# A change to a kernel

A Trainium2 kernel in raw Bass. Each change is traced through the code before it is run; then its result is given, and at the end why.

## The inputs

From the reference program:

~~~python
kernel_name = 'mk_gps_d1_gnn_r32_3e2af1'
~~~

The reference program's inputs, by name, type and shape:

~~~text
x: float32 [3125, 256]
src: int32 [50000]
dst: int32 [50000]
edge_type_8: int32 [50000]
L0_gnn_basis: float32 [4, 256, 256]
L0_gnn_comp: float32 [8, 4]
L0_gnn_loop_w: float32 [256, 256]
L0_gnn_h_bias: float32 [256]
L0_gnn_ln_gamma: float32 [256]
L0_gnn_ln_beta: float32 [256]
L0_mix_W_qk: float32 [2, 256, 256]
L0_mix_b_qk: float32 [2, 256]
L0_mix_W_v: float32 [256, 256]
L0_mix_b_v: float32 [256]
L0_mix_gamma: float32 [256]
L0_mix_beta: float32 [256]
L0_ffn_router_w: float32 [32, 256]
L0_ffn_router_b: float32 [32]
L0_ffn_W1: float32 [32, 256, 64]
L0_ffn_b1: float32 [32, 64]
L0_ffn_W2: float32 [32, 64, 256]
L0_ffn_b2: float32 [32, 256]
~~~

## The kernel

This version passes the check below. Parts that the changes do not touch are left out, as marked.

~~~python
from contextlib import ExitStack
import concourse.bass as bass
from concourse import mybir
from concourse.bass import ds
P = 128
N, D, E = 3125, 256, 50000
R, B, X, H = 8, 4, 32, 64
KD = D // P
NT = -(-N // P)
LAST = N - (NT - 1) * P
NPAD = NT * P
WIN = 36
PAIR = 2
OCT = 8
NOCT = -(-E // (P * OCT))
ETAB = (NOCT + 1) * OCT
ROWG = 4
WROW = ROWG // PAIR
NWIN = ETAB // PAIR
TQ = 4
PAIRS = (NT - 1) // 2
MAXO = PAIRS // 2
CHAIN0 = MAXO + 2 + PAIRS + 3
STARTS = [23, 24, 25, 26, 27, 28, 29, 30, 31, 32, 34, 35, 37, 38, 39, 40, 42, 43, 44, 45, 46, 47, 48]
INLINE = len(STARTS)
STEP = {q: t for t, q in enumerate(STARTS)}
NPAIR = NT + X - 1
BIG = 3.0e38
GROUPS, GT = 5, NT // 5
GA = 3
EPS = 1e-5
FT = 4
ROW = 2 * D + 1
RANK0 = 512 // X * X
ROUND = float(3 << 22)
# ... lines 36 to 38 left out
ALU = mybir.AluOpType
ACT = mybir.ActivationFunctionType
AX = mybir.AxisListType
F32, BF16 = mybir.dt.float32, mybir.dt.bfloat16
I32, U32 = mybir.dt.int32, mybir.dt.uint32
def rows(t):
    return P if t < NT - 1 else LAST
def pairs_within(g):
    return [w for w in range(PAIRS + 1) if min(2 * w + 1, NT - 1) // GT == g]
def runs_of_reach():
    seen, q = [], CHAIN0
    while q < NOCT:
        n = 1
        while q + n < NOCT and q + n in STEP:
            n += 1
        seen.append((q - CHAIN0, n, sum(s <= q for s in STARTS)))
        q += n
    return seen
class Tally:
    def __init__(self, sem, at=0):
        self.sem, self.at = sem, at
    def mark(self, instruction, by=1):
        instruction.then_inc(self.sem, by)
        self.at += by
        return self.at
def gps_layer(nc, x, src_t, type_t, dst_t, dst_rows, basis, comp, loop_w, h_bias, ln_gamma, ln_beta,
              w_qk, b_qk, w_v, b_v, bn_gamma, bn_beta, router_w, router_b, w1_t, b1_t, w2_t, out):
    with ExitStack() as ctx:
        def sb(name, shape, dt=F32):
            return ctx.enter_context(nc.sbuf_tensor(name, shape, dt))
        def sem(name):
            return ctx.enter_context(nc.semaphore(name))
        xn_d = nc.dram_tensor("xn_d", [N, D], F32).ap()
        bounds_d = nc.dram_tensor("bounds_d", [2, NWIN], I32).ap()
        rows_d = nc.dram_tensor("rows_d", [N, 2 * D], F32).ap()
        acc_raw = sb("acc_raw", [P, KD * B * NPAD])
        acc = acc_raw[:, :].rearrange("p (c n) -> p c n", n=NPAD)
        both = sb("both", [P, NT * ROW])
        xn_raw = both[:, 0:NT * (D + 1)]
        xn = xn_raw.rearrange("p (t f) -> p t f", f=D + 1)
        xnt = both[:, NT * (D + 1):NT * ROW].rearrange("p (k n) -> p k n", n=NPAD)
# ... lines 80 to 97 left out
        wk = wk_et[:, 0:KD * D].rearrange("p (k f) -> p k f", k=KD)
# ... lines 99 to 106 left out
        before = sb("before", [P, P], BF16)
# ... lines 108 to 128 left out
        top = sb("top", [P, (PAIRS + 1) * KD])
        cols = sb("cols", [P, 8])
        qk_col = sb("qk_col", [P, 2, KD])
# ... lines 132 to 135 left out
        shift3 = sb("shift3", [3, D], BF16)
# ... lines 137 to 164 left out
        ps = [ctx.enter_context(nc.psum_tensor(f"ps{i}", [P, 512], F32)) for i in range(8)]
        ps_edge = ps[0:4]
        ps_mix = ps[4:6]
        ps_sum = ps[6:8]
# ... lines 169 to 172 left out
        weights_loaded = sem("weights_loaded")
# ... lines 174 to 185 left out
        turned = sem("turned")
        xnt_ready = sem("xnt_ready")
        types_loaded = sem("types_loaded")
        wts_made = sem("wts_made")
        wk_loaded = sem("wk_loaded")
        v_own = Tally(sem("v_own"))
# ... lines 192 to 204 left out
        max_mult = sem("max_mult")
        max_done = sem("max_done")
        shift_cols = sem("shift_cols")
        shift_turned = sem("shift_turned")
        shift_ready = sem("shift_ready")
# ... lines 210 to 293 left out
        at = 0
# ... lines 295 to 308 left out
        w1_flat = w1_sb.rearrange("p e k h -> p (e k h)")
        f_w = gath_flat[:, 0:2 * FT * KD * H].rearrange("p (j s h) -> p j s h", j=2, s=FT)
        f_hts = gath_flat[0:H + 1, 2 * FT * KD * H:2 * FT * (KD * H + P)].rearrange("p (j s n) -> p j s n", j=2, n=P)
        NG = NPAIR // FT
        block = ctx.enter_context(nc.Block())
        def edge_schedule(octet):
            for i in range(MAXO):
                octet(i, "max", i)
            q = MAXO
            octet(q, "max_last", None)
            octet(q + 1, "sum_first", None)
            q += 2
            for i in range(PAIRS - 1):
                octet(i + q, "sum", i)
            q += PAIRS - 1
            octet(q, "sum_last", PAIRS - 1)
            octet(q + 1, "small_a", None)
            octet(q + 2, "small_b", None)
            octet(q + 3, "small_c", None)
            assert q + 4 == CHAIN0
            for i in range(CHAIN0, NOCT):
                octet(i, "chain", None)
        def load_x(eng, t, c):
            if t >= 3:
                eng.wait_ge(c.y_made, t - 2)
            eng.dma_start(xr[0:rows(t), t % 3, :], x[t * P:t * P + rows(t), :]).then_inc(c.x_in[t % 3], 16)
        def store_row(eng, t, c):
            eng.wait_ge(c.x2n_made, t + 1)
            eng.dma_start(rows_d[t * P:t * P + rows(t), :], rowbuf[0:rows(t), t % 3, :]).then_inc(c.stored[t % 3], 16)
        def load_first(eng, done):
            eng.dma_start(acc_raw[:, 0:X * KD * H], w1_t).then_inc(done, 16)
            eng.dma_start(b1_sb, b1_t).then_inc(done, 16)
        def load_second(eng, done):
            eng.dma_start(w2_sb, w2_t).then_inc(done, 16)
        def stores_of(j):
            return len(range(j, NT, 3))
        def row_values(eng, row, greatest):
            return nc.values_load_multi_w_load_instructions(row, engines=(eng.engine,), min_val=0, max_val=greatest)[1]
        @block.sync
        def _(sp):
            sp.dma_start(dstr_i[0:ETAB // ROWG, :], dst_rows.rearrange("(r g) e -> r (g e)", g=ROWG)).then_inc(rows_loaded, 16)
            for g in range(GROUPS):
                full = GT if g < GROUPS - 1 else GT - 1
                a = g * GT * P
                if g == GROUPS - 1:
                    sp.wait_ge(pad_zeroed, 1)
                    sp.dma_start(xn[0:LAST, NT - 1, 0:D], x[(NT - 1) * P:N, :]).then_inc(x_loaded[g], 16)
                sp.dma_start(xn[:, g * GT:g * GT + full, 0:D],
                             x[a:a + full * P, :].rearrange("(t p) f -> p t f", p=P)).then_inc(x_loaded[g], 16)
            for g in range(GROUPS):
                full = GT if g < GROUPS - 1 else GT - 1
                a = g * GT * P
                sp.wait_ge(ln_done, g + 1)
                sp.wait_ge(ln_act, (g + 1) * GA)
                sp.dma_start(xn_d[a:a + full * P, :].rearrange("(t p) f -> p t f", p=P),
                             xn[:, g * GT:g * GT + full, 0:D]).then_inc(xn_stored, 16)
            sp.dma_start(xn_d[(NT - 1) * P:N, :], xn[0:LAST, NT - 1, 0:D]).then_inc(xn_stored, 16)
            sp.dma_start(wk[:, :, :], w_qk[1].rearrange("(k p) f -> p k f", p=P)).then_inc(wk_loaded, 16)
            for dst, frm in ((cmat[:, :, 0:D], loop_w.rearrange("(k p) f -> p k f", p=P)),
                             (wq[:, :, :], w_qk[0].rearrange("(k p) f -> p k f", p=P)),
                             (wv[:, :, :], w_v.rearrange("(k p) f -> p k f", p=P)),
                             (rw[:, :], router_w),
                             (rb_row[:, :], router_b.rearrange("(a e) -> a e", a=1)),
                             (bv_bc[:, :], b_v.rearrange("(a f) -> a f", a=1).to_broadcast([P, D])),
                             (gam_bc[:, :], ln_gamma.rearrange("(a f) -> a f", a=1).to_broadcast([P, D]))):
                sp.dma_start(dst, frm).then_inc(weights_loaded, 16)
            with nc.allow_non_contiguous_dma(reason="a few short bias vectors as columns"):
                for dst, frm in ((qk_col[:, 0, :], b_qk[0]), (qk_col[:, 1, :], b_qk[1]), (bn_col[:, 0, :], bn_gamma),
                                 (bn_col[:, 1, :], bn_beta), (hb_col[:, 0, :], h_bias), (hb_col[:, 1, :], ln_beta)):
                    sp.dma_start(dst, frm.rearrange("(k p) -> p k", p=P)).then_inc(weights_loaded, 16)
            def load_basis(m):
                sp.dma_start(basis_sb[m], basis[:, m * P:(m + 1) * P, :].rearrange("b p f -> p b f")).then_inc(basis_loaded[m], 16)
            sp.wait_ge(keyed, NT)
            sp.wait_ge(summed, NT)
            load_basis(0)
            for t in range(3):
                load_x(sp, t, once)
            sp.wait_ge(s_turned, 1)
            sp.wait_ge(lam_mult, 1)
            load_basis(1)
            for t in range(NT):
                if t == NT - 1:
                    sp.wait_ge(once.pre_done, NT)
                    load_first(sp, ffn_loaded)
                store_row(sp, t, once)
                if t + 3 < NT:
                    load_x(sp, t + 3, once)
            load_second(sp, w2_loaded)
            sp.wait_ge(f_stored, 16 * NT)
        @block.gpsimd
        def _(pool):
# ... lines 400 to 425 left out
            g.memset(acc_raw[:, :], 0.0).then_inc(acc_zeroed, 1)
            pool.wait_ge(xn_stored, 16 * (GROUPS + 1))
            pool.wait_ge(tables_loaded, 32)
            pool.wait_ge(rel_ready, 1)
            def octet(q, beside, i):
                for k in range(OCT):
                    pool.wait_ge(multiplied, OCT * q + k + 1)
                    g.indirect_dma_start(gath[:, k, :], None, xn_d,
                                         bass.IndirectOffsetOnAxis(ap=src_i[:, OCT * q + k:OCT * q + k + 1], axis=0)).then_inc(gathered[k], 16)
# ... lines 435 to 437 left out
            with pool.If(redo > 0):
                with pool.Fori(0, NOCT * OCT) as t:
                    pool.wait_ge(slow_step, (2 * NT + 2) * t + 1)
                    g.tensor_copy(idx_st[:, 0:1], src_i[:, ds(t, 1)]).then_inc(slow_idx, 1)
                    pool.wait_ge(slow_idx, t + 1)
                    pool.sem_inc(slow_seen, 1)
# ... lines 444 to 459 left out
                                     f_ys[0:n, t * D:(t + 1) * D], None).then_inc(f_stored, 16)
        @block.scalar
        def _(act):
            s = nc.scalar
            act.dma_start(comp_bc[:, :], comp.rearrange("(a r) b -> a (r b)", a=1).to_broadcast([P, R * B])).then_inc(types_loaded, 16)
            act.dma_start(type_i[:, :], type_t).then_inc(types_loaded, 16)
            act.dma_start(dst_i[:, :], dst_t).then_inc(tables_loaded, 16)
            act.dma_start(src_i[:, :], src_t).then_inc(tables_loaded, 16)
            act.wait_ge(bounds_ready, 1)
            act.dma_start(bounds_d[0, :].rearrange("(r g) -> r g", g=WROW), low[:, :]).then_inc(bounds_stored, 16)
            act.dma_start(bounds_d[1, :].rearrange("(r g) -> r g", g=WROW), span[:, :]).then_inc(bounds_stored, 16)
            act.wait_ge(bounds_stored, 32)
            act.dma_start(base_bc, bounds_d[0:1, :].to_broadcast([P, NWIN])).then_inc(bounds_loaded, 16)
# ... lines 473 to 475 left out
            def xnt_out(w):
                n = 2 * P if w < PAIRS else P
                act.wait_ge(turned, w + 1)
                s.copy(xnt[:, :, 2 * P * w:2 * P * w + n],
                       ps[4 + w % 4][:, :].rearrange("p (k n) -> p k n", k=KD)[:, :, 0:n]).then_inc(xnt_ready, 1)
            for g in range(GROUPS):
                act.wait_ge(var_ready, g + 1)
# ... lines 483 to 491 left out
            def keep_router():
                act.wait_ge(rwt_turned, 1)
                s.copy(rwt[:, :, :], ps_sum[0][:, 0:KD * X].rearrange("p (k e) -> p k e", k=KD)).then_inc(rwt_ready, 1)
            def octet(q, beside, i):
                if beside == "chain":
                    if q - 2 in STEP:
                        second_root(STEP[q - 2], once)
                    if q - 1 in STEP:
                        gelu(STEP[q - 1], once)
                        first_root(STEP[q - 1], once)
                    if q - 2 in STEP:
                        keep_x2nt(STEP[q - 2], once)
                def first(j):
                    if beside in ("sum", "sum_last"):
                        act.wait_ge(summed, 2 * i + 1)
                        act.wait_ge(keyed, 2 * i + j + 2)
                        s.activation(et[:, j, :], ps_mix[j][:, 0:D], ACT.Exp).then_inc(exped, 1)
                if beside == "small_b":
                    act.wait_ge(var_ready, GROUPS + 1)
                    s.activation(rstd[:, 0:KD], mv[:, 0:KD, 1], ACT.Sqrt, bias=eps_col[:, :]).then_inc(std_ready, 1)
                first(0)
                if beside == "sum_first":
                    act.wait_ge(keyed, 1)
                    s.activation(et[0:LAST, 0, :], ps_mix[0][0:LAST, 0:D], ACT.Exp).then_inc(exped, 1)
                if beside in ("sum", "sum_last"):
                    first(1)
                if beside == "small_c":
                    keep_router()
                    act.wait_ge(m_mult, 1)
                    s.copy(cmat[:, :, D:2 * D], ps_mix[0][:, :].rearrange("p (k f) -> p k f", k=KD)).then_inc(m_copied, 1)
                if beside == "small_a":
                    act.wait_ge(s_turned, 2)
                    s.copy(tnt, ps_mix[0][:, :].rearrange("p (k d) -> p k d", k=KD)).then_inc(s_copied, 1)
                    s.copy(wqt, ps_mix[1][:, :].rearrange("p (m i) -> p m i", m=KD)).then_inc(s_copied, 1)
            def gelu(t, c):
                n = rows(t)
                act.wait_ge(c.pre_done, t + 1)
                if t >= 2:
                    act.wait_ge(c.y_made, t - 1)
                s.activation(h[0:n, t % 2, :], ps_mix[t % 2][0:n, 0:D], ACT.Gelu).then_inc(c.gelu_done, 1)
            def first_root(t, c):
                n = rows(t)
                act.wait_ge(c.var_a, t + 1)
                s.activation(rs_a[0:n, :], mv_a[0:n, 1:2], ACT.Sqrt, bias=eps_col[0:n, :]).then_inc(c.std_a, 1)
            def second_root(t, c):
                n = rows(t)
                act.wait_ge(c.var_b, t + 1)
                s.activation(rs_b[0:n, :], mv_b[0:n, 1:2], ACT.Sqrt, bias=eps_col[0:n, :]).then_inc(c.std_b, 1)
            def keep_x2nt(t, c):
                n = rows(t)
                act.wait_ge(c.turned, t + 1)
                if t >= 2:
                    act.wait_ge(c.logits, t - 1)
                s.copy(x2nt[:, t % 2, :, 0:n],
                       ps_sum[0][:, 0:KD * P].rearrange("p (k n) -> p k n", k=KD)[:, :, 0:n]).then_inc(c.copied, 1)
# ... lines 547 to 578 left out
            def load_w1(g):
                experts = row_values(act, pair_i[0:1, 0, FT * g:FT * (g + 1)], X - 1)
                if g >= 2:
                    act.wait_ge(f_hid, g - 1)
                for f in range(FT):
                    s.copy(f_w[:, g % 2, f, :], w1_flat[:, ds(experts[f] * (KD * H), KD * H)]).then_inc(f_w1, 1)
                return experts
            def keep_turned(g):
                for j, t in enumerate(range(FT * g, min(FT * g + FT, NT), 2)):
                    n = min(2, NT - t)
                    act.wait_ge(f_turned, t + n)
                    s.copy(xts[:, t * D:(t + n) * D], ps[6 + j][:, 0:n * D]).then_inc(f_xt, n)
            experts = {}
            for g in range(2):
                experts[g] = load_w1(g)
            keep_turned(0)
            for g in range(NG):
# ... lines 596 to 598 left out
                for f in range(FT):
                    s.activation(f_hts[0:H, g % 2, f, :], ps[4 + g % 2][0:H, f * P:(f + 1) * P], ACT.Relu,
                                 bias=b1_sb[:, ds(experts[g][f], 1)]).then_inc(f_relu, 1)
                keep_turned(g + 1)
                if g + 2 < NG:
                    experts[g + 2] = load_w1(g + 2)
        @block.tensor
        def _(pe):
            t_ = nc.tensor
            pe.wait_ge(consts_made, 7)
            def turn(w):
                tiles = [2 * w, 2 * w + 1] if w < PAIRS else [NT - 1]
                pe.wait_ge(ln_done, tiles[-1] // GT + 1)
                pe.wait_ge(ln_act, (tiles[-1] // GT + 1) * GA)
                if w >= 4:
                    pe.wait_ge(xnt_ready, w - 3)
                for j, t in enumerate(tiles):
                    for k in range(KD):
                        ins = t_.transpose(ps[4 + w % 4][:, k * 2 * P + j * P:k * 2 * P + j * P + P],
                                           xn[:, t, k * P:(k + 1) * P], ident[:, :])
                ins.then_inc(turned, 1)
            for g in range(GROUPS):
                for w in pairs_within(g):
                    turn(w)
            pe.sem_inc(multiplied, OCT)
            def turn_router():
                pe.wait_ge(weights_loaded, 16 * 13)
                for k in range(KD):
                    ins = t_.transpose(ps_sum[0][:, k * X:(k + 1) * X], rw[:, k * P:(k + 1) * P], ident[0:X, 0:X])
                ins.then_inc(rwt_turned, 1)
            def edges(q, quarter):
                if quarter % 2 == 0:
                    pe.wait_ge(wmat_built, 2 * q + quarter // 2 + 1)
                pair = range(PAIR * quarter, PAIR * quarter + PAIR)
                pe.wait_ge(added, KD * (4 * q + quarter + 1))
                for m in range(KD):
                    for k in pair:
                        if m == 0:
                            pe.wait_ge(gathered[k], 16 * q + 16)
                        ins = t_.matmul(ps_edge[quarter][:, m * B * WIN:(m + 1) * B * WIN], gath[:, k, m * P:(m + 1) * P],
                                        wmat[:, k, :, :].rearrange("p b w -> p (b w)"), start=k == pair[0], stop=k == pair[-1])
                        if m == KD - 1:
                            ins.then_inc(multiplied, 1)
            def key_max(m, first, n):
                pe.wait_ge(wk_loaded, 16)
                pe.wait_ge(xnt_ready, PAIRS + 1)
                for k in range(KD):
                    ins = t_.matmul(ps_mix[m][:, 0:n], wk[:, k, m * P:(m + 1) * P],
                                    xnt[:, k, ds(first, n)], start=k == 0, stop=k == KD - 1)
                ins.then_inc(max_mult, 1)
            def keys(j, t, n):
                for k in range(KD):
                    t_.matmul(ps_mix[j][0:n, 0:D], xnt[:, k, P * t:P * t + n], wk[:, k, :], start=k == 0, stop=False)
                t_.matmul(ps_mix[j][0:n, 0:D], onesb[0:3, 0:n], shift3[:, :], start=False, stop=True).then_inc(keyed, 1)
            def weigh(j, tile, n, start, stop):
                for m in range(KD):
                    ins = t_.matmul(ps_sum[m][:, 0:D + 1], et[0:n, j, m * P:(m + 1) * P], tile,
                                    start=start, stop=stop)
                ins.then_inc(summed, 1)
            def early(t, c):
                n = rows(t)
                if t >= 2:
                    pe.wait_ge(c.gelu_done, t - 1)
                    pe.wait_ge(c.y_made, t - 1)
                bank = ps_mix[t % 2][0:n, :]
                for k in range(KD):
                    t_.matmul(bank, xnt[:, k, P * t:P * t + n], cmat[:, k, :], start=k == 0, stop=False)
                t_.matmul(bank, onesb[0:3, 0:n], bias3[:, :], start=False, stop=True)
            def product(t, first, last, c):
                n = rows(t)
                for f in range(first, last):
                    m, b = f // B, f % B
                    pe.wait_ge(basis_loaded[m], 16)
                    ins = t_.matmul(ps_mix[t % 2][0:n, 0:D], acc[:, f, t * P:t * P + n], basis_sb[m][:, b, :],
                                    start=False, stop=f == KD * B - 1, skip_group_check=True)
                if last == KD * B:
                    ins.then_inc(c.pre_done, 1)
            def turn_row(t, c):
                n = rows(t)
                pe.wait_ge(c.x2n_made, t + 1)
                if t >= 1:
                    pe.wait_ge(c.copied, t)
                for k in range(KD):
                    ins = t_.transpose(ps_sum[0][:, k * P:k * P + n], rowbuf[0:n, t % 3, k * P:(k + 1) * P], ident[0:n, 0:n])
                ins.then_inc(c.turned, 1)
            def logits(t, c):
                n = rows(t)
                pe.wait_ge(c.copied, t + 1)
                if t >= 1:
                    pe.wait_ge(c.routed, t)
                for k in range(KD):
                    t_.matmul(ps_sum[1][0:n, 0:X], x2nt[:, t % 2, k, 0:n], rwt[:, k, :], start=k == 0, stop=False)
                t_.matmul(ps_sum[1][0:n, 0:X], ones_row[:, 0:n], rb_row[:, :], start=False, stop=True).then_inc(c.logits, 1)
            def turn_wq():
                pe.wait_ge(weights_loaded, 16 * 13)
                pe.wait_ge(exped, NT)
                for m in range(KD):
                    for k in range(KD):
                        ins = t_.transpose(ps_mix[1][:, m * D + k * P:m * D + (k + 1) * P],
                                           wq[:, k, m * P:(m + 1) * P], ident[:, :])
                ins.then_inc(s_turned, 1)
            def turn_sums():
                pe.wait_ge(tn_ready, 2)
                for m in range(KD):
                    for k in range(KD):
                        ins = t_.transpose(ps_mix[0][:, k * D + m * P:k * D + (m + 1) * P],
                                           tn[:, m, k * P:(k + 1) * P], ident[:, :])
                ins.then_inc(s_turned, 1)
            def lam_product():
                pe.wait_ge(weights_loaded, 16 * 13)
                pe.wait_ge(s_copied, 2)
                for m in range(KD):
                    for k in range(KD):
                        ins = t_.matmul(ps_sum[0][:, m * D:(m + 1) * D], tnt[:, k, m * P:(m + 1) * P], wv[:, k, :],
                                        start=k == 0, stop=k == KD - 1)
                ins.then_inc(lam_mult, 1)
            def m_product():
                pe.wait_ge(bn_ready, 2)
                for k in range(KD):
                    for m in range(KD):
                        t_.matmul(ps_mix[0][:, k * D:(k + 1) * D], wqt[:, m, k * P:(k + 1) * P], lam[:, m, :],
                                  start=m == 0, stop=m == KD - 1)
                for k in range(KD):
                    for m in range(KD):
                        ins = t_.matmul(ps_mix[1][:, k:k + 1], lam[:, m, k * P:(k + 1) * P], qk_col[:, 0, m:m + 1],
                                        start=m == 0, stop=m == KD - 1)
                ins.then_inc(m_mult, 1)
            def to_rows(n, bank, done):
                for c in range(n):
                    ins = t_.matmul(bank[0:3, c * P:(c + 1) * P], parts[:, c, :], identb[:, :], start=True, stop=True)
                ins.then_inc(done, 1)
            def piece(q, quarter, beside, i):
                j = quarter // 2
                if beside == "chain":
                    chain(q, quarter)
                elif beside == "max":
                    pe.wait_ge(max_done, 4 * i + quarter + 1)
                    key_max(quarter % 2, 2 * P * (2 * i + j), 2 * P)
                elif beside == "max_last" and quarter < 2:
                    pe.wait_ge(max_done, 2 * PAIRS + quarter + 1)
                    key_max(quarter, (NT - 1) * P, LAST)
                elif beside == "max_last" and quarter == 3:
                    pe.wait_ge(shift_cols, 1)
                    to_rows(KD, ps_sum[0], shift_turned)
                elif beside == "sum_first" and quarter == 1:
                    pe.wait_ge(shift_ready, 1)
                    pe.wait_ge(xnt_ready, PAIRS + 1)
                    keys(0, NT - 1, LAST)
                elif beside == "sum_first" and quarter == 3:
                    pe.wait_ge(exped, 1)
                    weigh(0, xn[0:LAST, NT - 1, :], LAST, True, False)
                elif beside in ("sum", "sum_last") and quarter < 2:
                    pe.wait_ge(exped, 2 * i + 1)
# ... lines 752 to 774 left out
            def chain(q, quarter):
                t, back = STEP.get(q), STEP.get(q - 2)
                if t is not None:
                    if quarter == 0:
                        early(t, once)
                    else:
                        pe.wait_ge(added, KD * (OCT // PAIR * q + 4))
                    if quarter == 1:
                        product(t, 0, 2, once)
                if back is not None and quarter == 2:
                    turn_row(back, once)
                if t is not None and quarter == 2:
                    product(t, 2, 5, once)
                if t is not None and quarter == 3:
                    product(t, 5, KD * B, once)
                if back is not None and quarter == 3:
                    logits(back, once)
            def octet(q, beside, i):
                for quarter in range(4):
                    edges(q, quarter)
                    piece(q, quarter, beside, i)
# ... lines 796 to 844 left out
            def turn_tiles(g):
                for t in range(FT * g, min(FT * g + FT, NT)):
                    pe.wait_ge(f_in[t], 16)
                    if t >= FT:
                        pe.wait_ge(f_xt, t - t % 2 - FT + 2)
                    n = rows(t)
                    for k in range(KD):
                        at = t % 2 * D + k * P
                        ins = t_.transpose(ps[6 + t % FT // 2][:, at:at + n], token[0:n, t, k * P:(k + 1) * P], ident[0:n, 0:n])
                    ins.then_inc(f_turned, 1)
            def hidden(g, tiles):
                pe.wait_ge(f_xt, min(FT * g + FT, NT))
                if g >= 2:
                    pe.wait_ge(f_relu, FT * (g - 1))
                for f in range(FT):
                    pe.wait_ge(f_w1, FT * g + f + 1)
                    for k in range(KD):
                        ins = t_.matmul(ps[4 + g % 2][0:H, f * P:(f + 1) * P], f_w[:, g % 2, f, k * H:(k + 1) * H],
                                        xts[:, ds(tiles[f] * D + k * P, P)], start=k == 0, stop=k == KD - 1)
                ins.then_inc(f_hid, 1)
            def outer(g, experts):
                for f in range(FT):
                    pe.wait_ge(f_relu, FT * g + f + 1)
                    if g >= 2:
                        pe.wait_ge(f_y, FT * (g - 2) + f // 2 * 2 + 2)
                    t_.matmul(ps[g % 2 * 2 + f // 2][:, f % 2 * D:(f % 2 + 1) * D], f_hts[:, g % 2, f, :],
                              w2_sb[:, ds(experts[f] * D, D)], start=True, stop=True).then_inc(f_out, 1)
# ... lines 872 to 887 left out
        def _(v):
            d = nc.vector
            def own(at):
                v.wait_ge(v_own.sem, at)
# ... lines 892 to 900 left out
            own(at)
            d.tensor_tensor(span[:, :], high[:, :], low[:, :], ALU.subtract).then_inc(bounds_ready, 1)
            def statistics(g):
                v.wait_ge(x_loaded[g], 16 if g < GROUPS - 1 else 32)
                for t in range(g * GT, (g + 1) * GT):
                    at = v_own.mark(d.bn_stats(stats[:, t % GT, :], xn[:, t, 0:D]))
                own(at)
                for t in range(g * GT, (g + 1) * GT):
                    at = v_own.mark(d.bn_aggr(mv[:, t, :], stats[:, t % GT, :]))
                own(at)
                v.sem_inc(var_ready, 1)
            def normalise(g):
                v.wait_ge(std_ready, g + 1)
                cut = slice(g * GT, (g + 1) * GT)
                at = v_own.mark(d.reciprocal(rstd[:, cut], rstd[:, cut]))
                own(at)
                d.scalar_tensor_tensor(nmr[:, cut], mv[:, cut, 0], -1.0, rstd[:, cut], ALU.mult, ALU.mult).then_inc(rstd_ready, 1)
                for t in range(g * GT + GA, (g + 1) * GT):
                    at = v_own.mark(d.tensor_scalar(xn[:, t, 0:D], xn[:, t, 0:D], mv[:, t, 0:1], rstd[:, t:t + 1], ALU.subtract, ALU.mult))
                own(at)
                v.sem_inc(ln_done, 1)
            def pick_weights(j):
                a, b = j * TQ * OCT, min((j + 1) * TQ * OCT, ETAB)
                n = b - a
                if j > 0:
                    v.wait_ge(wts_made, j)
                at = v_own.mark(d.tensor_tensor(is_type[:, 0:n, :], type_i[:, a:b].unsqueeze(2).to_broadcast([P, n, R]),
                                                iota[:, 0:R].unsqueeze(1).to_broadcast([P, n, R]), ALU.is_equal))
                own(at)
                at = v_own.mark(d.tensor_tensor(picked[:, 0:n, :, :], is_type[:, 0:n, :].unsqueeze(2).to_broadcast([P, n, B, R]),
                                                comp_bc[:, :].rearrange("p (r b) -> p b r", b=B).unsqueeze(1).to_broadcast([P, n, B, R]), ALU.mult))
                own(at)
                d.tensor_reduce(wts[:, :, a:b].rearrange("p b t -> p t b"), picked[:, 0:n, :, :], AX.X, ALU.add).then_inc(wts_made, 1)
            for g in range(GROUPS + 1):
                if g < GROUPS:
                    statistics(g)
                if g > 0:
                    normalise(g - 1)
                if g == 0:
                    v.wait_ge(consts_made, 7)
                    v.wait_ge(types_loaded, 32)
                    pick_weights(0)
            v.wait_ge(bounds_loaded, 48)
            v.wait_ge(tables_loaded, 32)
            d.tensor_tensor(rel[:, :].rearrange("p (w j) -> p w j", j=PAIR), dst_i[:, :].rearrange("p (w j) -> p w j", j=PAIR),
                            base_bc.unsqueeze(2).to_broadcast([P, NWIN, PAIR]), ALU.subtract).then_inc(rel_ready, 1)
            v.wait_ge(rel_ready, 1)
            def build_hit(q, half):
                w = OCT // 2
                n = 2 * q + half
                cut = ds(OCT * q + half * w, w) if not isinstance(q, int) else slice(OCT * q + half * w, OCT * q + half * w + w)
                v.wait_ge(wmat_built, n) if not isinstance(q, int) or n > 0 else None
                d.tensor_tensor(hit[:, :, :], rel[:, cut].unsqueeze(2).to_broadcast([P, w, WIN]),
                                iota[:, 0:WIN].unsqueeze(1).to_broadcast([P, w, WIN]), ALU.is_equal).then_inc(hit_built, 1)
            def build_weights(q, half):
                w = OCT // 2
                n = 2 * q + half
                cut = ds(OCT * q + half * w, w) if not isinstance(q, int) else slice(OCT * q + half * w, OCT * q + half * w + w)
                if not isinstance(q, int) or q > 0:
                    v.wait_ge(multiplied, OCT * q + half * w + w)
                v.wait_ge(wts_made, q // TQ + 1)
                v.wait_ge(hit_built, n + 1)
                d.tensor_tensor(wmat[:, half * w:half * w + w, :, :], hit[:, :, :].unsqueeze(2).to_broadcast([P, w, B, WIN]),
                                wts[:, :, cut].rearrange("p b t -> p t b").unsqueeze(3).to_broadcast([P, w, B, WIN]),
                                ALU.mult).then_inc(wmat_built, 1)
            for half in range(2):
                build_hit(0, half)
                build_weights(0, half)
            def add_identity():
                for k in range(KD):
                    blockk = cmat[:, k, k * P:(k + 1) * P]
                    if k == 0:
                        v.wait_ge(weights_loaded, 16 * 13)
                    at = v_own.mark(d.tensor_tensor(blockk, blockk, ident[:, :], ALU.add))
                own(at)
                v.sem_inc(loopw_ready, 1)
            v.wait_ge(acc_zeroed, 1)
            v.sem_inc(added, 4 * KD)
            v.sem_inc(max_done, 2)
            def add_edges(q, half, bases):
                for w in range(half * OCT // PAIR // 2, (half + 1) * OCT // PAIR // 2):
                    v.wait_ge(multiplied, OCT * q + PAIR * (w + 1) + OCT)
                    for m in range(KD):
                        place = acc[:, m * B:(m + 1) * B, ds(bases[w], WIN)]
                        v.wait_ge(added, KD * (OCT // PAIR * q + w + 3) + m + 1)
                        d.tensor_tensor(place, place, ps_edge[w][:, m * B * WIN:(m + 1) * B * WIN].rearrange("p (b w) -> p b w", w=WIN),
                                        ALU.add).then_inc(added, 1)
                    if w % 2 == 0:
                        build_hit(q + 1, half)
                build_weights(q + 1, half)
            def reduce_max(i, m, n):
                v.wait_ge(max_mult, 2 * i + m + 1)
                d.tensor_reduce(top[:, ds(2 * i + m, 1)], ps_mix[m][:, 0:n], AX.X, ALU.max).then_inc(max_done, 1)
            def first_stats(t, c):
                n = rows(t)
                v.wait_ge(c.gelu_done, t + 1)
                at = c.own.mark(d.bn_stats(stat_a[0:n, :], h[0:n, t % 2, :]))
                v.wait_ge(c.x_in[t % 3], 16 * (t // 3 + 1))
                if t >= 3:
                    v.wait_ge(c.stored[t % 3], 16 * (t // 3))
                c.own.mark(d.tensor_tensor(rowbuf[0:n, t % 3, D:2 * D], ps_mix[t % 2][0:n, D:2 * D], xr[0:n, t % 3, :], ALU.add))
                v.wait_ge(c.own.sem, at)
                d.bn_aggr(mv_a[0:n, :], stat_a[0:n, :]).then_inc(c.var_a, 1)
                v.wait_ge(c.var_a, t + 1)
                d.scalar_tensor_tensor(y[0:n, :], h[0:n, t % 2, :], mv_a[0:n, 0:1], gam_bc[0:n, :], ALU.subtract, ALU.mult).then_inc(c.y_made, 1)
            def second_stats(t, c):
                n = rows(t)
                x2 = rowbuf[0:n, t % 3, D:2 * D]
                v.wait_ge(c.std_a, t + 1)
                at = c.own.mark(d.reciprocal(rs_a[0:n, :], rs_a[0:n, :]))
                v.wait_ge(c.y_made, t + 1)
                v.wait_ge(c.own.sem, at)
                at = c.own.mark(d.scalar_tensor_tensor(x2, y[0:n, :], rs_a[0:n, :], x2, ALU.mult, ALU.add))
                v.wait_ge(c.own.sem, at)
                at = c.own.mark(d.bn_stats(stat_b[0:n, :], x2))
                v.wait_ge(c.own.sem, at)
                d.bn_aggr(mv_b[0:n, :], stat_b[0:n, :]).then_inc(c.var_b, 1)
            def finish_row(t, c):
                n = rows(t)
                v.wait_ge(c.std_b, t + 1)
                v.wait_ge(c.var_b, t + 1)
                at = c.own.mark(d.reciprocal(rs_b[0:n, :], rs_b[0:n, :]))
                v.wait_ge(c.own.sem, at)
                d.tensor_scalar(rowbuf[0:n, t % 3, 0:D], rowbuf[0:n, t % 3, D:2 * D], mv_b[0:n, 0:1], rs_b[0:n, :],
                                ALU.subtract, ALU.mult).then_inc(c.x2n_made, 1)
            def route(t, c):
                n = rows(t)
# ... lines 1028 to 1036 left out
                if t >= 1:
                    v.wait_ge(c.routed, t)
                d.tensor_tensor(oh_sum[:, t + 1, :], oh_sum[:, t, :], oh[:, t, :], ALU.add).then_inc(c.routed, 1)
            def split3(ncol, at):
                own(at)
                at = v_own.mark(d.tensor_copy(parts[:, 0:ncol, 0], cols[:, 0:ncol]))
                own(at)
                at = v_own.mark(d.tensor_tensor(rest[:, 0, 0:ncol], cols[:, 0:ncol], parts[:, 0:ncol, 0], ALU.subtract))
                own(at)
                at = v_own.mark(d.tensor_copy(parts[:, 0:ncol, 1], rest[:, 0, 0:ncol]))
                own(at)
                at = v_own.mark(d.tensor_tensor(rest[:, 1, 0:ncol], rest[:, 0, 0:ncol], parts[:, 0:ncol, 1], ALU.subtract))
                own(at)
                return d.tensor_copy(parts[:, 0:ncol, 2], rest[:, 1, 0:ncol])
            def check_reach():
                at = v_own.mark(d.tensor_reduce(high[0:1, 0:1], span_row[:, :], AX.X, ALU.max))
                own(at)
                v_own.mark(d.tensor_scalar(wide[:, :], high[0:1, 0:1], float(WIN - 1), None, ALU.is_gt))
                at = v_own.mark(d.tensor_tensor(reach[:, :], base_row[0:1, CHAIN0 * OCT // PAIR:NOCT * OCT // PAIR], reach[:, :], ALU.subtract))
                own(at)
                at = v_own.mark(d.tensor_reduce(late[:, 0:1], reach[:, :], AX.X, ALU.min))
                own(at)
                at = v_own.mark(d.tensor_scalar(late[:, 1:2], late[:, 0:1], 0.0, None, ALU.is_lt))
                own(at)
                d.tensor_tensor(flag[:, :], late[:, 1:2], wide[:, :], ALU.max).then_inc(flag_ready, 1)
            def octet(q, beside, i):
                bases = row_values(v, base_row[0:1, ds(OCT // PAIR * q, OCT // PAIR)], N - 1)
                add_edges(q, 0, bases)
                if beside == "max":
                    reduce_max(2 * i, 0, 2 * P)
                    reduce_max(2 * i, 1, 2 * P)
                elif beside == "max_last":
                    reduce_max(PAIRS, 0, LAST)
                    reduce_max(PAIRS, 1, LAST)
                    v.wait_ge(max_done, 2 * PAIRS + 4)
                    v.wait_ge(weights_loaded, 16 * 13)
                    at = v_own.mark(d.tensor_reduce(cols[:, 4:4 + KD], top[:, :].rearrange("p (i m) -> p m i", m=KD), AX.X, ALU.max))
                    own(at)
                    at = v_own.mark(d.tensor_tensor(cols[:, 6:6 + KD], cols[:, 4:4 + KD], qk_col[:, 1, :], ALU.add))
                    own(at)
                    at = v_own.mark(d.tensor_tensor(cols[:, 0:KD], qk_col[:, 1, :], cols[:, 6:6 + KD], ALU.subtract))
                    split3(KD, at).then_inc(shift_cols, 1)
                elif beside == "chain":
                    if q == CHAIN0:
                        v_own.mark(d.memset(oh[:, NT - 1, :], 0.0))
                        v_own.mark(d.memset(oh_sum[:, 0, :], 0.0))
                        own(v_own.at)
                    if q - 2 in STEP:
# ... lines 1085 to 1089 left out
                elif beside == "small_a":
# ... lines 1091 to 1094 left out
                    for m in range(KD):
                        d.tensor_scalar(tn[:, m, :], ps_sum[m][:, 0:D], cols[:, m:m + 1], None, ALU.mult).then_inc(tn_ready, 1)
                elif beside == "small_b":
                    add_identity()
# ... lines 1099 to 1108 left out
                    v.sem_inc(var_ready, 1)
                    v.wait_ge(std_ready, GROUPS + 1)
                    at = v_own.mark(d.reciprocal(rstd[:, 0:KD], rstd[:, 0:KD]))
                    own(at)
# ... lines 1113 to 1117 left out
                    for m in range(KD):
                        d.tensor_scalar(lam[:, m, :], lam[:, m, :], bn_col[:, 1, m:m + 1], None, ALU.add).then_inc(bn_ready, 1)
                elif beside == "small_c":
                    v.wait_ge(m_mult, 1)
                    v_own.mark(d.tensor_copy(cols[:, 0:KD], hb_col[:, 0, :]))
                    at = v_own.mark(d.tensor_tensor(cols[:, KD:2 * KD], ps_mix[1][:, 0:KD], hb_col[:, 1, :], ALU.add))
                    split3(4, at).then_inc(cols_ready, 1)
                add_edges(q, 1, bases)
                if TQ * (q + 1) * OCT < ETAB:
                    pick_weights(q + 1)
                if q == 0:
                    check_reach()
                if beside == "max":
                    reduce_max(2 * i + 1, 0, 2 * P)
                    reduce_max(2 * i + 1, 1, 2 * P)
                elif beside == "max_last":
                    v.wait_ge(shift_turned, 1)
                    d.tensor_copy(shift3[:, :], ps_sum[0][0:3, 0:D]).then_inc(shift_ready, 1)
                elif beside == "chain" and q - 1 in STEP:
                    second_stats(STEP[q - 1], once)
                elif beside == "small_c":
                    v.wait_ge(bias_turned, 1)
                    d.tensor_copy(bias3[:, :], ps_sum[1][0:3, :]).then_inc(bias_ready, 1)
            edge_schedule(octet)
            v.wait_ge(flag_ready, 1)
# ... lines 1143 to 1161 left out
            with v.If(redo > 0):
# ... lines 1163 to 1172 left out
                with v.Fori(0, NOCT * OCT) as t:
                    a = (2 * NT + 2) * t
                    v.wait_ge(slow_step, a + 1)
                    d.tensor_copy(far_w.unsqueeze(2), wts[:, :, ds(t, 1)])
                    d.tensor_copy(far_dst, dst_i[:, ds(t, 1)]).then_inc(slow_step, 1)
                    with v.Fori(0, NT) as w:
                        v.wait_ge(slow_step, a + 2 * w + 2)
# ... lines 1180 to 1215 left out
            def floor_of_tiles(out, numbers, at):
                own(at)
                at = v_own.mark(d.tensor_scalar(out, numbers, 1.0 / P, 0.5 / P - 0.5, ALU.mult, ALU.add))
                own(at)
                at = v_own.mark(d.tensor_scalar(out, out, ROUND, None, ALU.add))
                own(at)
                at = v_own.mark(d.tensor_scalar(out, out, -ROUND, None, ALU.add))
                own(at)
                return at
# ... lines 1225 to 1278 left out
            def finish(t):
                n = rows(t)
                place = f_ys[0:n, t * D:(t + 1) * D]
                v.wait_ge(f_in[t], 16)
                d.tensor_tensor(place, place, token[0:n, t, D:2 * D], ALU.add).then_inc(f_rows, 1)
# ... lines 1284 to 1294 left out
_INS = ["x", "src_t", "type_t", "dst_t", "dst_rows", "L0_gnn_basis", "L0_gnn_comp", "L0_gnn_loop_w", "L0_gnn_h_bias",
# ... lines 1296 to 1313 left out
def kernel(**inputs):
# ... lines 1315 to 1320 left out
    for name in _INS:
        a = laid[name]
        arrays[f"in_{name}"] = a
        args.append(nc.dram_tensor(f"in_{name}", a.shape, mybir.dt.from_np(a.dtype), kind="ExternalInput").ap())
    args.append(nc.dram_tensor("out_0", (N, D), F32, kind="ExternalOutput").ap())
# ... lines 1326 to 1329 left out
~~~

## The check

Each version is built for the chip and then run in the instruction-level simulator with its race detector on. The run must end, and the outputs must be finite and agree with the reference within bounds. A version can fail by a data race, a semaphore race, a deadlock, NaN or inf, wrong values, a read of memory that it has not written, or a refusal by the build. The simulator fills memory that was never written with NaN and refuses most reads of bytes that still belong to an earlier tile.

## Change 1, to the kernel above

~~~diff
--- before.py
+++ after.py
@@ -19,9 +19,9 @@
 NWIN = ETAB // PAIR
 TQ = 4
 PAIRS = (NT - 1) // 2
-MAXO = PAIRS // 2
-CHAIN0 = MAXO + 2 + PAIRS + 3
-STARTS = [23, 24, 25, 26, 27, 28, 29, 30, 31, 32, 34, 35, 37, 38, 39, 40, 42, 43, 44, 45, 46, 47, 48]
+AHEAD = PAIRS - 2
+CHAIN0 = 2 + PAIRS + 3
+STARTS = [17, 18, 19, 21, 23, 25, 27, 29, 31, 32, 34, 35, 37, 38, 39, 40, 42, 43, 44, 45, 46, 47, 48]
 INLINE = len(STARTS)
 STEP = {q: t for t, q in enumerate(STARTS)}
 NPAIR = NT + X - 1
@@ -312,12 +312,9 @@
         NG = NPAIR // FT
         block = ctx.enter_context(nc.Block())
         def edge_schedule(octet):
-            for i in range(MAXO):
-                octet(i, "max", i)
-            q = MAXO
-            octet(q, "max_last", None)
-            octet(q + 1, "sum_first", None)
-            q += 2
+            octet(0, "max_last", None)
+            octet(1, "sum_first", None)
+            q = 2
             for i in range(PAIRS - 1):
                 octet(i + q, "sum", i)
             q += PAIRS - 1
@@ -363,7 +360,6 @@
                 sp.dma_start(xn_d[a:a + full * P, :].rearrange("(t p) f -> p t f", p=P),
                              xn[:, g * GT:g * GT + full, 0:D]).then_inc(xn_stored, 16)
             sp.dma_start(xn_d[(NT - 1) * P:N, :], xn[0:LAST, NT - 1, 0:D]).then_inc(xn_stored, 16)
-            sp.dma_start(wk[:, :, :], w_qk[1].rearrange("(k p) f -> p k f", p=P)).then_inc(wk_loaded, 16)
             for dst, frm in ((cmat[:, :, 0:D], loop_w.rearrange("(k p) f -> p k f", p=P)),
                              (wq[:, :, :], w_qk[0].rearrange("(k p) f -> p k f", p=P)),
                              (wv[:, :, :], w_v.rearrange("(k p) f -> p k f", p=P)),
@@ -463,6 +459,7 @@
             s = nc.scalar
             act.dma_start(comp_bc[:, :], comp.rearrange("(a r) b -> a (r b)", a=1).to_broadcast([P, R * B])).then_inc(types_loaded, 16)
             act.dma_start(type_i[:, :], type_t).then_inc(types_loaded, 16)
+            act.dma_start(wk[:, :, :], w_qk[1].rearrange("(k p) f -> p k f", p=P)).then_inc(wk_loaded, 16)
             act.dma_start(dst_i[:, :], dst_t).then_inc(tables_loaded, 16)
             act.dma_start(src_i[:, :], src_t).then_inc(tables_loaded, 16)
             act.wait_ge(bounds_ready, 1)
@@ -617,9 +614,25 @@
                         ins = t_.transpose(ps[4 + w % 4][:, k * 2 * P + j * P:k * 2 * P + j * P + P],
                                            xn[:, t, k * P:(k + 1) * P], ident[:, :])
                 ins.then_inc(turned, 1)
-            for g in range(GROUPS):
-                for w in pairs_within(g):
-                    turn(w)
+            def key_max(w, bank):
+                n = 2 * P if w < PAIRS else LAST
+                pe.wait_ge(wk_loaded, 16)
+                pe.wait_ge(xnt_ready, w + 1 if w < AHEAD else PAIRS + 1)
+                for m in range(KD):
+                    for k in range(KD):
+                        ins = t_.matmul(bank[:, m * 2 * P:m * 2 * P + n], wk[:, k, m * P:(m + 1) * P],
+                                        xnt[:, k, 2 * P * w:2 * P * w + n], start=k == 0, stop=k == KD - 1)
+                ins.then_inc(max_mult, 1)
+            for g in range(GROUPS + 1):
+                if g < GROUPS:
+                    for w in pairs_within(g):
+                        turn(w)
+                if g >= 1:
+                    for w in pairs_within(g - 1):
+                        if w < AHEAD:
+                            if w >= 4:
+                                pe.wait_ge(max_done, w - 3)
+                            key_max(w, ps[w % 4])
             pe.sem_inc(multiplied, OCT)
             def turn_router():
                 pe.wait_ge(weights_loaded, 16 * 13)
@@ -630,6 +643,8 @@
                 if quarter % 2 == 0:
                     pe.wait_ge(wmat_built, 2 * q + quarter // 2 + 1)
                 pair = range(PAIR * quarter, PAIR * quarter + PAIR)
+                if q == 0:
+                    pe.wait_ge(max_done, AHEAD)
                 pe.wait_ge(added, KD * (4 * q + quarter + 1))
                 for m in range(KD):
                     for k in pair:
@@ -639,13 +654,6 @@
                                         wmat[:, k, :, :].rearrange("p b w -> p (b w)"), start=k == pair[0], stop=k == pair[-1])
                         if m == KD - 1:
                             ins.then_inc(multiplied, 1)
-            def key_max(m, first, n):
-                pe.wait_ge(wk_loaded, 16)
-                pe.wait_ge(xnt_ready, PAIRS + 1)
-                for k in range(KD):
-                    ins = t_.matmul(ps_mix[m][:, 0:n], wk[:, k, m * P:(m + 1) * P],
-                                    xnt[:, k, ds(first, n)], start=k == 0, stop=k == KD - 1)
-                ins.then_inc(max_mult, 1)
             def keys(j, t, n):
                 for k in range(KD):
                     t_.matmul(ps_mix[j][0:n, 0:D], xnt[:, k, P * t:P * t + n], wk[:, k, :], start=k == 0, stop=False)
@@ -731,18 +739,14 @@
                 j = quarter // 2
                 if beside == "chain":
                     chain(q, quarter)
-                elif beside == "max":
-                    pe.wait_ge(max_done, 4 * i + quarter + 1)
-                    key_max(quarter % 2, 2 * P * (2 * i + j), 2 * P)
-                elif beside == "max_last" and quarter < 2:
-                    pe.wait_ge(max_done, 2 * PAIRS + quarter + 1)
-                    key_max(quarter, (NT - 1) * P, LAST)
-                elif beside == "max_last" and quarter == 3:
+                elif beside == "max_last" and quarter < PAIRS + 1 - AHEAD:
+                    key_max(AHEAD + quarter, ps[4 + quarter])
+                elif beside == "sum_first" and quarter == 0:
                     pe.wait_ge(shift_cols, 1)
-                    to_rows(KD, ps_sum[0], shift_turned)
-                elif beside == "sum_first" and quarter == 1:
+                    to_rows(KD, ps_sum[1], shift_turned)
+                elif beside == "sum_first" and quarter == 2:
                     pe.wait_ge(shift_ready, 1)
-                    pe.wait_ge(xnt_ready, PAIRS + 1)
+                    pe.wait_ge(max_done, PAIRS + 1)
                     keys(0, NT - 1, LAST)
                 elif beside == "sum_first" and quarter == 3:
                     pe.wait_ge(exped, 1)
@@ -940,6 +944,13 @@
                     v.wait_ge(consts_made, 7)
                     v.wait_ge(types_loaded, 32)
                     pick_weights(0)
+            def reduce_max(w, bank):
+                n = 2 * P if w < PAIRS else LAST
+                v.wait_ge(max_mult, w + 1)
+                d.tensor_reduce(top[:, KD * w:KD * (w + 1)], bank[:, :].rearrange("p (m n) -> p m n", m=KD)[:, :, 0:n],
+                                AX.X, ALU.max).then_inc(max_done, 1)
+            for w in range(4):
+                reduce_max(w, ps[w % 4])
             v.wait_ge(bounds_loaded, 48)
             v.wait_ge(tables_loaded, 32)
             d.tensor_tensor(rel[:, :].rearrange("p (w j) -> p w j", j=PAIR), dst_i[:, :].rearrange("p (w j) -> p w j", j=PAIR),
@@ -966,6 +977,8 @@
             for half in range(2):
                 build_hit(0, half)
                 build_weights(0, half)
+            for w in range(4, AHEAD):
+                reduce_max(w, ps[w % 4])
             def add_identity():
                 for k in range(KD):
                     blockk = cmat[:, k, k * P:(k + 1) * P]
@@ -976,7 +989,6 @@
                 v.sem_inc(loopw_ready, 1)
             v.wait_ge(acc_zeroed, 1)
             v.sem_inc(added, 4 * KD)
-            v.sem_inc(max_done, 2)
             def add_edges(q, half, bases):
                 for w in range(half * OCT // PAIR // 2, (half + 1) * OCT // PAIR // 2):
                     v.wait_ge(multiplied, OCT * q + PAIR * (w + 1) + OCT)
@@ -988,9 +1000,6 @@
                     if w % 2 == 0:
                         build_hit(q + 1, half)
                 build_weights(q + 1, half)
-            def reduce_max(i, m, n):
-                v.wait_ge(max_mult, 2 * i + m + 1)
-                d.tensor_reduce(top[:, ds(2 * i + m, 1)], ps_mix[m][:, 0:n], AX.X, ALU.max).then_inc(max_done, 1)
             def first_stats(t, c):
                 n = rows(t)
                 v.wait_ge(c.gelu_done, t + 1)
@@ -1062,20 +1071,12 @@
             def octet(q, beside, i):
                 bases = row_values(v, base_row[0:1, ds(OCT // PAIR * q, OCT // PAIR)], N - 1)
                 add_edges(q, 0, bases)
-                if beside == "max":
-                    reduce_max(2 * i, 0, 2 * P)
-                    reduce_max(2 * i, 1, 2 * P)
-                elif beside == "max_last":
-                    reduce_max(PAIRS, 0, LAST)
-                    reduce_max(PAIRS, 1, LAST)
-                    v.wait_ge(max_done, 2 * PAIRS + 4)
-                    v.wait_ge(weights_loaded, 16 * 13)
-                    at = v_own.mark(d.tensor_reduce(cols[:, 4:4 + KD], top[:, :].rearrange("p (i m) -> p m i", m=KD), AX.X, ALU.max))
-                    own(at)
-                    at = v_own.mark(d.tensor_tensor(cols[:, 6:6 + KD], cols[:, 4:4 + KD], qk_col[:, 1, :], ALU.add))
-                    own(at)
-                    at = v_own.mark(d.tensor_tensor(cols[:, 0:KD], qk_col[:, 1, :], cols[:, 6:6 + KD], ALU.subtract))
-                    split3(KD, at).then_inc(shift_cols, 1)
+                if beside == "max_last":
+                    for j in range(2):
+                        reduce_max(AHEAD + j, ps[4 + j])
+                elif beside == "sum_first":
+                    v.wait_ge(shift_turned, 1)
+                    d.tensor_copy(shift3[:, :], ps_sum[1][0:3, 0:D]).then_inc(shift_ready, 1)
                 elif beside == "chain":
                     if q == CHAIN0:
                         v_own.mark(d.memset(oh[:, NT - 1, :], 0.0))
@@ -1127,12 +1128,16 @@
                     pick_weights(q + 1)
                 if q == 0:
                     check_reach()
-                if beside == "max":
-                    reduce_max(2 * i + 1, 0, 2 * P)
-                    reduce_max(2 * i + 1, 1, 2 * P)
-                elif beside == "max_last":
-                    v.wait_ge(shift_turned, 1)
-                    d.tensor_copy(shift3[:, :], ps_sum[0][0:3, 0:D]).then_inc(shift_ready, 1)
+                if beside == "max_last":
+                    reduce_max(PAIRS, ps[4 + PAIRS - AHEAD])
+                    v.wait_ge(weights_loaded, 16 * 13)
+                    v.wait_ge(max_done, PAIRS + 1)
+                    at = v_own.mark(d.tensor_reduce(cols[:, 4:4 + KD], top[:, :].rearrange("p (i m) -> p m i", m=KD), AX.X, ALU.max))
+                    own(at)
+                    at = v_own.mark(d.tensor_tensor(cols[:, 6:6 + KD], cols[:, 4:4 + KD], qk_col[:, 1, :], ALU.add))
+                    own(at)
+                    at = v_own.mark(d.tensor_tensor(cols[:, 0:KD], qk_col[:, 1, :], cols[:, 6:6 + KD], ALU.subtract))
+                    split3(KD, at).then_inc(shift_cols, 1)
                 elif beside == "chain" and q - 1 in STEP:
                     second_stats(STEP[q - 1], once)
                 elif beside == "small_c":
~~~

### Trace

1. Hunks, in order.
 - Constants: `AHEAD = PAIRS - 2`, `CHAIN0`, `STARTS`.
 - `edge_schedule`: the six "max" octets go; max_last is octet 0 and sum_first octet 1.
 - sync and scalar: the `wk` DMA moves from SP to the ACT queue (`wk_loaded`).
 - tensor: new `key_max(w, bank)`, run among the turns into ps[0..3]; `max_mult` once per pair.
 - `edges`: `max_done` wait for q == 0. The old `key_max` goes.
 - `piece`: the last three pairs go into ps[4..6]; `to_rows` moves to ps_sum[1], octet 1.
 - vector: new `reduce_max`; reductions before the octets; `sem_inc(max_done, 2)` removed; the shift work moves later.

2. Constants. N = 3125 gives NT = 25, LAST = 53, PAIRS = 12, NOCT = 49, AHEAD = 10 and CHAIN0 = 17. Sum octets are 2 to 12, sum_last is 13, and small_a to small_c are 14 to 16; `assert q + 4 == CHAIN0` gives 17. STARTS still has 23 entries, the last 48. No printed line uses MAXO any more.

3. Do earlier starts read unfinished rows of `acc`? `product` follows `added >= KD * (4q + 4)`, which is 8 + 8q: the initial 8 plus every add of octets 0 to q-1. How many octets tile t needs depends on how `dst` is spread over the nodes; t = 0 starts at 17, t = 3 at 21 and t = 9 at 32. The tail from 31 on is unchanged, and `check_reach` sends a late case to the redo branch. `runs_of_reach` now yields 10 runs instead of 4; its consumer is left out. `check_reach` slices 32*4 = 128 entries, and the shape of `reach` is left out too.

4. Does the spaced chain block? At 23 tile 4 starts and `turn_row(3)` runs. `early(4)` wants gelu_done 3 and y_made 3, both of tile 2 (octet 19). Wider spacing only makes these counts older. The vector lines for finish_row and route are partly left out.

5. Moved `wk` load. The bytes are `wk_et[:, 0:KD * D]`. Old order put it behind `ln_done` 5 and `ln_act` 15 on SP; now no wait precedes it. Would another early user of these bytes race? The printed lines show wk_et only as this view, and the other views are left out, so nothing shows an overlap. The reader waits `wk_loaded` 16, and one DMA increments that semaphore. `weights_loaded` still has 7 + 6 = 13 transfers, matching 16 * 13.

6. Early pairs on PE. `pairs_within` gives {0,1}, {2,3,4}, {5,6}, {7,8,9}, {10,11,12}. PE order is: turns 0,1; turns 2-4, keys 0,1; turns 5,6, keys 2-4; turns 7-9, keys 5,6; turns 10-12, keys 7-9. Key 4 waits `max_done` 1, which DVE gives only after `normalise(4)`. Is there a cycle? `normalise(4)` needs `std_ready` 5 from ACT. By then PE has turned pairs 0 to 6. If ACT copied group 3's pairs before its fifth root, it would want `turned` 8 and everything would stop; if it copies each group one iteration late, it wants only pairs 5 and 6, already turned. The body of that ACT loop is left out, so the cycle is not established.

7. The remainder of that stretch, with the late copy order. Reductions 0 to 3 bring `max_done` to 4, which frees keys 4 to 7. Key 8 waits for 5, and reduction 4 follows rel and weights for octet 0. Those wait on `bounds_loaded`, `tables_loaded` and `wts_made`, none from PE; `build_weights(0, ...)` has no `multiplied` wait. Turn 10 wants `xnt_ready` 7, pair 6, already turned. Pool's gathers wait for `pe.sem_inc(multiplied, OCT)`, which now follows key 9; no reduction waits on a gather. No cycle here.

8. Banks in that stretch. Key w writes ps[w % 4]; reuse at w waits `max_done >= w - 3`, so reduction w-4 has completed. Turns and ACT copies use ps[4..7], a disjoint set. Each bank holds m = 0 at columns 0:256 and m = 1 at 256:512. The second `start` clears written-bits of the whole bank, as the Trainium skill's PSUM page says, but the m = 0 group is already stopped and its data remains. The reduce reads a [P, 2, n] view and writes `top[:, 2w:2w+2]`; for w = 12, n = 53 is what was written. `top` has 26 columns and all are filled. One PSUM input to VectorE is legal.

9. Handover to edges. `edges(0, *)` waits `max_done` 10, so all reads of ps[0..3] are complete before the first edge matmul. `added` begins at 8, and the add waits for 7 and 8 are met.

10. Octet 0. Key 10 to ps4, 11 to ps5 and 12 to ps6 each wait `xnt_ready` 13, meaning ACT has emptied ps[4..7]. DVE's first half wants `multiplied` 10 and 12, then `max_mult` 11 and 12: PE has edges 0, key 10, edges 1, key 11, with no DVE result needed between. The second half wants 14 and 16, then `max_mult` 13. `reduce_max(PAIRS, ps[4 + 2])` names ps6, matching the writer. Then `v.wait_ge(max_done, PAIRS + 1)` covers all 13 same-engine writes of `top` before the read. The cols chain is fenced by `own`.

11. Octet 1. PE quarter 0 waits `shift_cols`, made at DVE's octet 0 end, which needs no PE product later than octet 0's. `to_rows` writes ps7, free since `xnt_ready` 13. DVE's first half wants `multiplied` 18 and 20, so edges 0 and 1 of octet 1, then `shift_turned`. PE quarter 2 needs `wmat_built` 4 (built in octet 0) and `added` 14 against 16, then `shift_ready`. `keys` writes ps4 after `max_done` 13. `weigh` at quarter 3 overwrites ps6 and ps7: the former's reader is covered by `max_done` 13, the latter's by `shift_ready`. No cycle and no unordered pair; octet 2's use of ps5 is covered by the same `max_done` wait.

12. Weights. `pick_weights(q + 1)` still runs at every octet from 0, ahead of `q // TQ + 1`. ACT had no branch for the removed "max" octets, so no ACT wait is left without its increment.

13. Weighing. No printed line yields a fault. The riskiest new access is key 4 onwards reusing ps[0..3]; `pe.wait_ge(max_done, w - 3)` closes the bank, and liveness rests on the left-out ACT copy order. Next come the earlier `wk` load into shared storage and the longer run list. A pass is expected, with deadlock the main alternative.

Verdict before the run: it passes the check (chance of passing: 77 in 100).

### Result

The version passed the check.

## Why change 1 passed

A near version failed with a data race:

~~~text
PsumBankConflict: PSUM bank conflict (core 0): PE WRITE(ps4) and the earlier Activation READ(ps4) both use PSUM bank 4, partitions 0-31, and nothing orders them: the earlier instruction is Activation instruction #43 and engine PE is only synchronized with Activation instructions through #41.
Prior Instruction I-2098 : ACT TensorCopy wait:S[turned]>=13 out=[dt.float32@both_set+9497:[[12825, 128], [3200, 2], [1, 128]]] in=[dt.float32@ps4_set:[[512, 128], [256, 2], [1, 128]]]  update:S[xnt_ready]++1
[cut]
~~~

From that version to this one:

~~~diff
--- before.py
+++ after.py
@@ -618,5 +618,5 @@
                 n = 2 * P if w < PAIRS else LAST
                 pe.wait_ge(wk_loaded, 16)
-                pe.wait_ge(xnt_ready, w + 1)
+                pe.wait_ge(xnt_ready, w + 1 if w < AHEAD else PAIRS + 1)
                 for m in range(KD):
                     for k in range(KD):
@@ -945,4 +945,11 @@
                     v.wait_ge(types_loaded, 32)
                     pick_weights(0)
+            def reduce_max(w, bank):
+                n = 2 * P if w < PAIRS else LAST
+                v.wait_ge(max_mult, w + 1)
+                d.tensor_reduce(top[:, KD * w:KD * (w + 1)], bank[:, :].rearrange("p (m n) -> p m n", m=KD)[:, :, 0:n],
+                                AX.X, ALU.max).then_inc(max_done, 1)
+            for w in range(4):
+                reduce_max(w, ps[w % 4])
             v.wait_ge(bounds_loaded, 48)
             v.wait_ge(tables_loaded, 32)
@@ -968,13 +975,8 @@
                                 wts[:, :, cut].rearrange("p b t -> p t b").unsqueeze(3).to_broadcast([P, w, B, WIN]),
                                 ALU.mult).then_inc(wmat_built, 1)
-            def reduce_max(w, bank):
-                n = 2 * P if w < PAIRS else LAST
-                v.wait_ge(max_mult, w + 1)
-                d.tensor_reduce(top[:, KD * w:KD * (w + 1)], bank[:, :].rearrange("p (m n) -> p m n", m=KD)[:, :, 0:n],
-                                AX.X, ALU.max).then_inc(max_done, 1)
             for half in range(2):
                 build_hit(0, half)
                 build_weights(0, half)
-            for w in range(AHEAD):
+            for w in range(4, AHEAD):
                 reduce_max(w, ps[w % 4])
             def add_identity():
~~~

The easiest place to break was bank reuse when octet 0 begins. `key_max(AHEAD + quarter, ps[4 + quarter])` writes ps4, ps5 and ps6, which are also the banks that `turn(w)` fills and ACT empties with `s.copy(xnt[...], ps[4 + w % 4]...)`. The line that keeps it right is `pe.wait_ge(xnt_ready, w + 1 if w < AHEAD else PAIRS + 1)`.

Pair 10 goes to ps4, whose last user is turn 12, since 12 % 4 = 0. The near version waited only `w + 1`, that is 11, before key 10. Its message shows exactly this: PE WRITE(ps4) against the ACT copy that waits `S[turned]>=13`, the copy of pair 12, with PE synchronized only through Activation #41 while the copy is #43. That is two copies short, 11 against 13. With `PAIRS + 1` = 13 all copies are complete before the write. The rule comes from the message, and the PSUM page of the Trainium skill supports it: two engines on one bank and quadrant must be ordered.

The early pairs are safe for another reason: they use ps[0..3], disjoint from ps[4..7], and reuse waits `pe.wait_ge(max_done, w - 3)`. The near version also ran all early reductions after the octet 0 weights; no message concerns that move.

The trace in hindsight. The forecast was right. Step 10 decided it: key 10 to ps4 waits `xnt_ready` 13, "meaning ACT has emptied ps[4..7]", the very wait the near version lacked. Step 13 nevertheless ranked another access as riskiest, the reuse of ps[0..3], and missed that ps4 is last filled by turn 12.

Step 7 holds in "Reductions 0 to 3 bring `max_done` to 4, which frees keys 4 to 7": key 7 needs `max_done` 4. Step 12 overstates in "still runs at every octet from 0": the guard `if TQ * (q + 1) * OCT < ETAB` ends it after octet 11, when `wts` is complete, so its conclusion stands.

Steps 3, 5 and 6 rested on left-out lines: the consumer of the 10 runs and the shape of `reach`, the other views of `wk_et`, and ACT's copy order. Step 4 left finish_row and route partly open. The pass settles these doubts for the checked run; for the chip they remain not run.

To carry over. When a matmul moves into banks that another engine is still draining, find the last earlier user of each bank by its rotation index, and check that the wait counts that user's drain, not the one for the data being read.
